# A change to a kernel

A Trainium2 kernel in raw Bass. Each change is traced through the code before it is run; then its result is given, and at the end why.

## The inputs

From the reference program:

~~~python
kernel_name = 'mk_macaron_d1_jaxref_r8_368061'
_drawn_inputs = setup_inputs
def setup_inputs(seed: int=0):
    np.random.seed(seed)
    _w = jnp.asarray
    def _L0_attn_setup():
        import jax, jax.numpy as jnp
        import numpy as np
        B, T, D = (8, 512, 128)
        def log_g(x):
            return jnp.where(x >= 0, jnp.log(jnp.maximum(x, 0) + 0.5), -jax.nn.softplus(-x))
        key = jax.random.key(seed)
        kx, kf, ki, kh = jax.random.split(key, 4)
        s = 1.0 / np.sqrt(D).astype(np.float32)
        return {'x': jax.random.normal(kx, (B, T, D), dtype=jnp.float32), 'Wf': jax.random.normal(kf, (D, D), dtype=jnp.float32) * s, 'Wi': jax.random.normal(ki, (D, D), dtype=jnp.float32) * s, 'Wh': jax.random.normal(kh, (D, D), dtype=jnp.float32) * s}
    _L0_attn_in = _L0_attn_setup()
    def _L0_ffn_setup():
        import jax, jax.numpy as jnp
        import numpy as np
        EPS = 1e-08
        def _ternary_linear(x, w):
            alpha = jnp.mean(jnp.abs(w))
            w_t = jnp.sign(w) * (jnp.abs(w) > 0.5 * alpha).astype(w.dtype)
            w_q = w + jax.lax.stop_gradient(w_t - w)
            d = x.shape[-1]
            rms = jnp.sqrt(jnp.sum(x * x, axis=-1, keepdims=True)) / jnp.sqrt(jnp.asarray(d, x.dtype))
            x_norm = x / (rms + EPS)
            return jnp.einsum('bsd,fd->bsf', x_norm, w_q)
        key = jax.random.key(seed)
        k1, k2, k3 = jax.random.split(key, 3)
        d_model, d_ff = (128, 512)
        B, S = (4, 512)
        x = jax.random.normal(k1, (B, S, d_model), dtype=jnp.float32)
        w_up = jax.random.normal(k2, (d_ff, d_model), dtype=jnp.float32) * 0.02
        w_down = jax.random.normal(k3, (d_model, d_ff), dtype=jnp.float32) * 0.02
        return {'x': x, 'w_up': w_up, 'w_down': w_down}
    _L0_ffn_in = _L0_ffn_setup()
    _d = {'L0_attn_x': _L0_attn_in['x'], 'L0_attn_Wf': _L0_attn_in['Wf'], 'L0_attn_Wi': _L0_attn_in['Wi'], 'L0_attn_Wh': _L0_attn_in['Wh'], 'L0_ffn_w_up': _L0_ffn_in['w_up'], 'L0_ffn_w_down': _L0_ffn_in['w_down']}
    _x0 = _d['L0_attn_x']
    _d['L0_attn_x'] = jax.random.normal(jax.random.fold_in(jax.random.key(seed), 1), (32, 256, 128), dtype=_x0.dtype)
    del _x0
    return _d
def setup_inputs(seed=0):
    import zlib
    import numpy as np
    out = dict(_drawn_inputs(seed))
    spreads = {}
    factors = {}
    for name, (base, spread) in spreads.items():
        noise = np.random.default_rng([zlib.crc32(name.encode()), seed]).standard_normal(out[name].shape)
        drawn = base * np.exp(spread * noise) if base else spread * noise
        out[name] = jnp.asarray(drawn.astype(out[name].dtype))
    for name, factor in factors.items():
        out[name] = (out[name] * factor).astype(out[name].dtype)
    return out
~~~

## The kernel

This version passes the check below.

~~~python
from contextlib import ExitStack
import concourse.bass as bass
from concourse import mybir
F32 = mybir.dt.float32
F16 = mybir.dt.float16
BF16 = mybir.dt.bfloat16
ALU = mybir.AluOpType
ACT = mybir.ActivationFunctionType
AXIS = mybir.AxisListType
P = 128
TILES = 4
GT = TILES * P
LN_EPS = 1e-5
RMS_EPS = 1e-8
H_SPLIT = 0.5
XN_SPLIT = 4096.0
POOL_TILES = 2
BY_ACT = 4
HALF = P // 2
OFF_DIAGONAL = -float(2 ** 60)
def build_macaron(nc, x_in, w_f, w_i, w_h, w_up, w_down, x_out):
    batch, seq, d = x_in.shape
    dff = w_up.shape[0]
    chunks = dff // P
    tiles = batch * seq // P
    groups = tiles // TILES
    assert d == P and chunks == 4 and GT % seq == 0 and groups % 2 == 0
    x_src = x_in.rearrange("b s d -> (b s) d").rearrange("(n p) d -> p n d", p=P)
    x_dst = x_out.rearrange("b s d -> (b s) d").rearrange("(n p) d -> p n d", p=P)
    with ExitStack() as ctx:
        def sb(name, shape, dt=F32):
            return ctx.enter_context(nc.sbuf_tensor(name, shape, dt))
        def sem(name):
            return ctx.enter_context(nc.semaphore(name))
        X = sb("X", [P, tiles, d])
        ident = sb("ident", [P, P])
        ident16 = sb("ident16", [P, P], BF16)
        off_diag = sb("off_diag", [P, TILES, HALF], BF16)
        ones = sb("ones", [P, P])
        half = sb("half", [P, TILES, 3])
        minus_half = sb("minus_half", [P, TILES])
        up_raw = sb("up_raw", [P, chunks, d])
        down_raw = sb("down_raw", [P, dff])
        gate_raw = sb("gate_raw", [P, 3, d])
        magnitude = sb("magnitude", [P, 2, dff])
        signs = sb("signs", [P, 2, dff])
        abs_sum = sb("abs_sum", [P, 2])
        limit = sb("limit", [P, 2])
        up_w = sb("up_w", [P, dff], F16)
        down_w = sb("down_w", [P, chunks, d], F16)
        down_w_half = sb("down_w_half", [P, chunks, d], F16)
        gate_w = sb("gate_w", [P, 3, d])
        st = sb("st", [P, 3, 2, TILES, 6])
        mv = [sb(f"mv{l}", [P, tiles, 4]) for l in range(3)]
        neg_mean = [sb(f"neg_mean{l}", [P, tiles]) for l in range(3)]
        shift = [None, sb("shift1", [P, tiles]), sb("shift2", [P, 2 * TILES])]
        rstd1 = sb("rstd1", [P, tiles])
        scale = [sb("scale0", [P, tiles, 2]), None, sb("scale2", [P, tiles, 2])]
        var_eps = sb("var_eps", [P, 2, TILES])
        root = [sb(f"root{l}", [P, 2, TILES, 4]) for l in range(3)]
        den = [sb(f"den{l}", [P, 2, TILES, 2]) for l in range(3)]
        xn = sb("xn", [P, 2, TILES, d])
        xt_hi = sb("xt_hi", [P, 2, GT], F16)
        xt_lo = sb("xt_lo", [P, 2, GT], F16)
        h_hi = sb("h_hi", [P, 2, chunks, GT], F16)
        h_lo = sb("h_lo", [P, 2, chunks, GT], F16)
        square_junk = sb("square_junk", [P, 2, TILES, P], BF16)
        ssq = sb("ssq", [P, 2, TILES])
        rms = sb("rms", [P, 2, TILES])
        rms_den = sb("rms_den", [P, 4, TILES])
        y_scale = sb("y_scale", [P, 4, TILES])
        xt = sb("xt", [P, 2, GT])
        sig_h = sb("sig_h", [P, 2, GT])
        sig_i = sb("sig_i", [P, 2, GT])
        cand = sb("cand", [P, 2, GT])
        inject = sb("inject", [P, 2, GT])
        hidden = sb("hidden", [P, 2, GT])
        T = ctx.enter_context(nc.psum_tensor("T", [P, GT], F32))
        G = ctx.enter_context(nc.psum_tensor("G", [P, TILES, P], F32))
        U01 = ctx.enter_context(nc.psum_tensor("U01", [P, 2, GT], F32))
        U23 = ctx.enter_context(nc.psum_tensor("U23", [P, 2, GT], F32))
        Y = ctx.enter_context(nc.psum_tensor("Y", [P, 2, TILES, d], F32))
        U = [U01, U23]
        Z = [[U01[:, 0, :], U01[:, 1, :], U23[:, 0, :]],
             [U23[:, 1, :], Y[:, 0].rearrange("p t d -> p (t d)"), Y[:, 1].rearrange("p t d -> p (t d)")]]
        O = G
        def z(g):
            if g == 1:
                return [Z[1][0], Z[0][0], Z[0][1]]
            return [Z[0][0], Z[1][1], Z[0][2]] if g == 2 else Z[g % 2]
        LAST = 2 * groups - 1
        scaled = cand[:, 0, :].rearrange("p (t d) -> p t d", d=d)
        def gram_of(F):
            return T[:].rearrange("p (t e) -> p t e", e=P) if F == LAST else G
        def down_tile(F, t):
            return U01[:, t // 2, t % 2 * d:(t % 2 + 1) * d] if F == LAST else Y[:, F % 2, t, :]
        total = [G[:, 0, 0:1], U23[:, 1, 0:1]]
        x_loaded = [sem(f"x_loaded{g}") for g in range(groups)]
        x_stored = sem("x_stored")
        w_up_loaded, w_down_loaded, w_gate_loaded = sem("w_up_loaded"), sem("w_down_loaded"), sem("w_gate_loaded")
        consts_set, ident_zero, floor_set = sem("consts_set"), sem("ident_zero"), sem("floor_set")
        wsum_done, wtotal_done, limit_done = sem("wsum_done"), sem("wtotal_done"), sem("limit_done")
        mask_done = sem("mask_done")
        signs_done, ternary_done = sem("signs_done"), sem("ternary_done")
        w_turned, gate_taken = sem("w_turned"), sem("gate_taken")
        var_first, den_first, xn_first = sem("var_first"), sem("den_first"), sem("xn_first")
        stats_done = [sem(f"stats_done{l}") for l in range(3)]
        mv_done = [sem(f"mv_done{l}") for l in range(3)]
        var_set = [sem(f"var_set{l}") for l in range(3)]
        root_done = [sem(f"root_done{l}") for l in range(3)]
        den_done = [sem(f"den_done{l}") for l in range(3)]
        rstd_done = [sem(f"rstd_done{l}") for l in range(3)]
        shift_done = [None, sem("shift_done1"), sem("shift_done2")]
        xn_act_ready = sem("xn_act_ready")
        xn_ready, xt_ready, xt_taken, hi_ready = sem("xn_ready"), sem("xt_ready"), sem("xt_taken"), sem("hi_ready")
        up_ready, gelu_done = sem("up_ready"), sem("gelu_done")
        h_hi_done, h_lo_done, w_halved = sem("h_hi_done"), sem("h_lo_done"), sem("w_halved")
        gram_done, ssq_done, rms_ready = sem("gram_done"), sem("ssq_done"), sem("rms_ready")
        rms_den_done, y_scale_done = sem("rms_den_done"), sem("y_scale_done")
        down_done, ffn_added, last_added = sem("down_done"), sem("ffn_added"), sem("last_added")
        scaled_done, pool_added, rows_added = sem("scaled_done"), sem("pool_added"), sem("rows_added")
        last_down = sem("last_down")
        gate_ready, sig_done, cand_done = sem("gate_ready"), sem("sig_done"), sem("cand_done")
        inject_done, scan_done = sem("inject_done"), sem("scan_done")
        turned_back, rnn_added = sem("turned_back"), sem("rnn_added")
        block = ctx.enter_context(nc.Block())
        def cols(g, n=TILES):
            return slice(g * TILES, g * TILES + n)
        def rides_with(F):
            l, k = (0, F) if F < groups else (2, F - groups)
            return (l, k + 5) if k + 5 < groups else None
        def rider(l, g):
            return None if g < 5 else g - 5 if l == 0 else g - 5 + groups
        alone = [F for F in range(2 * groups) if not rides_with(F)]
        def rstd(l, c):
            return rstd1[:, c:c + 1] if l == 1 else scale[l][:, c, 0:1]
        def y_factor(F, t):
            if not rides_with(F):
                return y_scale[:, F % 4, t:t + 1]
            l, g = rides_with(F)
            return scale[l][:, g * TILES + t, 1:2]
        def y_ready(engine, F):
            if rides_with(F):
                l, g = rides_with(F)
                engine.wait_ge(rstd_done[l], g + 1)
            else:
                engine.wait_ge(y_scale_done, alone.index(F) + 1)
        def by_both(n):
            return groups + 2 <= n <= 2 * groups
        def of_ffn(F):
            return F % groups
        def diagonal_by_max(F):
            return F >= 2 * groups - 4 or F == groups - 2
        def last_tile_late(F):
            return 1 <= F < groups - 2 or groups < F < 2 * groups - 5
        def up_within_down(F):
            return 2 * groups - 4 <= F < LAST
        @block.sync
        def _(sp):
            for g in range(groups):
                sp.dma_start(X[:, cols(g), :], x_src[:, cols(g), :]).then_inc(x_loaded[g], 16)
                if g == 1:
                    sp.dma_start(up_raw[:], w_up.rearrange("(c p) d -> p c d", p=P)).then_inc(w_up_loaded, 16)
                    sp.dma_start(down_raw[:], w_down).then_inc(w_down_loaded, 16)
                    for n, w in enumerate((w_h, w_i, w_f)):
                        sp.dma_start(gate_raw[:, n, :], w).then_inc(w_gate_loaded, 16)
            for g in range(groups - 2):
                sp.wait_ge(ffn_added, groups + g + 1)
                sp.dma_start(x_dst[:, cols(g), :], X[:, cols(g), :]).then_inc(x_stored, 16)
            sp.wait_ge(last_added, 1)
            sp.dma_start(x_dst[:, tiles - 4:tiles - 2, :], X[:, tiles - 4:tiles - 2, :]).then_inc(x_stored, 16)
            sp.wait_ge(pool_added, 1)
            sp.dma_start(x_dst[:, tiles - 8:tiles - 6, :], X[:, tiles - 8:tiles - 6, :]).then_inc(x_stored, 16)
            sp.wait_ge(rows_added, 1)
            sp.dma_start(x_dst[:, tiles - 6:tiles - 4, :], X[:, tiles - 6:tiles - 4, :]).then_inc(x_stored, 16)
            sp.wait_ge(x_stored, 16 * (groups + 2))
        @block.gpsimd
        def _(pool):
            eng = nc.gpsimd
            eng.memset(ident[:], 0.0).then_inc(ident_zero, 1)
            eng.memset(ones[:], 1.0).then_inc(consts_set, 1)
            eng.memset(half[:], 0.5).then_inc(consts_set, 1)
            eng.memset(minus_half[:], -0.5).then_inc(consts_set, 1)
            pool.wait_ge(ident_zero, 1)
            eng.affine_select(out=ident[:], in_=ident[:], compare_op=ALU.not_equal, fill=1.0, base=0,
                              pattern=[[-1, P]], channel_multiplier=1).then_inc(consts_set, 1)
            def gram_constants():
                eng.memset(ident16[:], 0.0).then_inc(ident_zero, 1)
                eng.memset(off_diag[:], OFF_DIAGONAL).then_inc(ident_zero, 1)
                pool.wait_ge(ident_zero, 3)
                eng.affine_select(out=ident16[:], in_=ident16[:], compare_op=ALU.not_equal, fill=1.0, base=0,
                                  pattern=[[-1, P]], channel_multiplier=1).then_inc(consts_set, 1)
                for n in range(2):
                    eng.affine_select(out=off_diag[:], in_=off_diag[:], compare_op=ALU.not_equal, fill=0.0, base=-n * HALF,
                                      pattern=[[0, TILES], [-1, HALF]], channel_multiplier=1).then_inc(mask_done, 1)
                    pool.wait_ge(mask_done, n + 1)
            def ln_moments(l, g):
                pool.wait_ge(mv_done[l], g + 1)
                eng.tensor_scalar(mv[l][:, cols(g), 2], mv[l][:, cols(g), 1], RMS_EPS ** 2, LN_EPS * RMS_EPS ** 2,
                                  ALU.mult, ALU.add).then_inc(var_set[l], 1)
                eng.tensor_scalar(neg_mean[l][:, cols(g)], mv[l][:, cols(g), 0], -1.0, 1.0,
                                  ALU.mult, ALU.mult).then_inc(var_set[l], 1)
            def ln_roots(l, g):
                F = rider(l, g)
                w = 2 if F is None else 3
                pool.wait_ge(var_set[l], 2 * (g if l == 0 else g + 1))
                if F is not None:
                    pool.wait_ge(ssq_done, F + 1)
                eng.tensor_tensor(root[l][:, g % 2, :, 0:w], mv[l][:, cols(g), 1:1 + w], half[:, :, 0:w],
                                  ALU.pow).then_inc(root_done[l], 1)
                pool.wait_ge(root_done[l], g + 1)
                if F is None:
                    eng.tensor_tensor(den[l][:, g % 2, :, 0], root[l][:, g % 2, :, 0], root[l][:, g % 2, :, 1],
                                      ALU.add).then_inc(den_done[l], 1)
                else:
                    pool.wait_ge(floor_set, 2)
                    eng.tensor_tensor(den[l][:, g % 2], root[l][:, g % 2, :, 0::2], root[l][:, g % 2, :, 1::2],
                                      ALU.add).then_inc(den_done[l], 1)
            def first_roots():
                pool.wait_ge(var_first, 1)
                eng.tensor_tensor(root[0][:, 0, :, 0:2], mv[0][:, cols(0), 1:3], half[:, :, 0:2], ALU.pow).then_inc(root_done[0], 1)
            def rnn_scales(g):
                pool.wait_ge(var_set[1], 2 * (g + 1))
                eng.tensor_tensor(rstd1[:, cols(g)], var_eps[:, g % 2, :], minus_half[:],
                                  ALU.pow).then_inc(rstd_done[1], 1)
                pool.wait_ge(rstd_done[1], g + 1)
                eng.tensor_tensor(shift[1][:, cols(g)], neg_mean[1][:, cols(g)], rstd1[:, cols(g)],
                                  ALU.mult).then_inc(shift_done[1], 1)
            def norm(n):
                l, g = divmod(n, groups)
                pool.wait_ge(rstd_done[l], g + 1)
                if n >= 2:
                    pool.wait_ge(xt_ready, n - 1)
                for t in range(POOL_TILES if by_both(n) else TILES):
                    c = g * TILES + t
                    m = eng.tensor_scalar(xn[:, n % 2, t, :], X[:, c, :], neg_mean[l][:, c:c + 1], rstd(l, c),
                                          ALU.add, ALU.mult)
                m.then_inc(xn_ready, 1)
            def rms_step(F):
                par = F % 2
                pool.wait_ge(ssq_done, F + 1)
                eng.tensor_tensor(rms[:, par, :], ssq[:, par, :], half[:, :, 0], ALU.pow).then_inc(rms_ready, 1)
                pool.wait_ge(rms_ready, alone.index(F) + 1)
                eng.tensor_scalar(rms_den[:, F % 4, :], rms[:, par, :], 2.0 / dff ** 0.5, 2.0 * H_SPLIT * RMS_EPS,
                                  ALU.mult, ALU.add).then_inc(rms_den_done, 1)
            def inject_step(g):
                pool.wait_ge(cand_done, g + 1)
                pool.wait_ge(sig_done, 3 * g + 2)
                if g >= 2:
                    pool.wait_ge(scan_done, g - 1)
                eng.tensor_tensor(inject[:, g % 2, :], sig_i[:, g % 2, :], cand[:, g % 2, :], ALU.mult).then_inc(inject_done, 1)
            gram_constants()
            for l in (0, 2):
                eng.memset(root[l][:, :, :, 3], 2.0 * H_SPLIT * RMS_EPS).then_inc(floor_set, 1)
            first_roots()
            ln_roots(0, 1)
            norm(1)
            ln_roots(0, 2)
            for g in range(2, 4):
                ln_moments(0, g + 1)
                norm(g)
                ln_roots(0, g + 1)
            norm(4)
            ln_moments(0, 5)
            ln_roots(0, 5)
            ln_moments(0, 6)
            for s in range(3, groups + 12):
                k, r = s, s - groups
                if k < groups - 3:
                    ln_roots(0, k + 3)
                elif k < groups:
                    rms_step(k - 2)
                if r != 1:
                    norm(s + 2)
                if r == 0:
                    rms_step(groups - 2)
                if r >= 0:
                    inject_step(r)
                if r == 0:
                    norm(s + 3)
                if r == 1:
                    rms_step(groups - 1)
                if s >= 12:
                    rnn_scales(s - 12)
                if k + 4 < groups:
                    ln_moments(0, k + 4)
            norm(2 * groups - 2)
            inject_step(groups - 4)
            norm(2 * groups - 1)
            ln_roots(2, 0)
            inject_step(groups - 3)
            norm(2 * groups)
            inject_step(groups - 2)
            ln_roots(2, 1)
            inject_step(groups - 1)
            norm(2 * groups + 1)
            ln_roots(2, 2)
            for q in range(groups):
                if 3 <= q < groups - 3:
                    ln_roots(2, q + 3)
                elif groups - 3 <= q:
                    rms_step(groups + q - 2)
                if q + 2 < groups:
                    norm(2 * groups + q + 2)
                if q < 3:
                    ln_roots(2, q + 3)
                if q < groups - 4:
                    ln_moments(2, q + 4)
            rms_step(2 * groups - 2)
            rms_step(2 * groups - 1)
            pool.wait_ge(scaled_done, 1)
            eng.tensor_tensor(X[:, tiles - 8:tiles - 6, :], X[:, tiles - 8:tiles - 6, :], scaled[:, 0:2, :], ALU.add).then_inc(pool_added, 1)
        @block.scalar
        def _(act):
            eng = nc.scalar
            act.preload_act_table(ACT.Gelu)
            def weight_magnitude(n):
                act.wait_ge(w_turned, n + 1)
                eng.activation(magnitude[:, n, :], Y[:, n].rearrange("p t d -> p (t d)"), ACT.Abs,
                               accum_out=abs_sum[:, n:n + 1]).then_inc(wsum_done, 1)
            def weight_signs(n):
                eng.activation(signs[:, n, :], Y[:, n].rearrange("p t d -> p (t d)"), ACT.Sign).then_inc(signs_done, 1)
            def high_part(F):
                n = F if F < groups else F + groups
                act.wait_ge(xt_ready, n + 1)
                if F >= 2:
                    act.wait_ge(up_ready, 2 * F - 2)
                eng.mul(xt_hi[:, F % 2, :], T[:], XN_SPLIT).then_inc(hi_ready, 1)
            def rnn_moments(g):
                act.wait_ge(mv_done[1], g + 1)
                if g >= 2:
                    act.wait_ge(rstd_done[1], g - 1)
                eng.activation(var_eps[:, g % 2, :], mv[1][:, cols(g), 1], ACT.Copy, bias=LN_EPS).then_inc(var_set[1], 1)
                eng.mul(neg_mean[1][:, cols(g)], mv[1][:, cols(g), 0], -1.0).then_inc(var_set[1], 1)
            def last_moments(g):
                act.wait_ge(mv_done[2], g + 1)
                eng.activation(mv[2][:, cols(g), 2], mv[2][:, cols(g), 1], ACT.Copy, bias=LN_EPS * RMS_EPS ** 2,
                               scale=RMS_EPS ** 2).then_inc(var_set[2], 1)
                eng.mul(neg_mean[2][:, cols(g)], mv[2][:, cols(g), 0], -1.0).then_inc(var_set[2], 1)
            def norm_tile(n, t):
                l, g = divmod(n, groups)
                act.wait_ge(shift_done[l], g + 1)
                act.wait_ge(xt_ready, n - 1)
                c = g * TILES + t
                eng.activation(xn[:, n % 2, t, :], X[:, c, :], ACT.Identity, bias=shift[l][:, c:c + 1],
                               scale=rstd(l, c)).then_inc(xn_act_ready, 1)
            def gelu(F, part):
                act.wait_ge(up_ready, 2 * F + part + 1)
                eng.activation(U[part][:], U[part][:], ACT.Gelu, scale=1.0 / XN_SPLIT).then_inc(gelu_done, 1)
            def h_high(F, part):
                act.wait_ge(gelu_done, 2 * F + part + 1)
                if F >= 2:
                    act.wait_ge(down_done, F - 1)
                eng.mul(h_hi[:, F % 2, 2 * part:2 * part + 2, :], U[part][:], H_SPLIT).then_inc(h_hi_done, 1)
            def scale_rows(F):
                y_ready(act, F)
                act.wait_ge(down_done, F + 1)
                for t in range(TILES):
                    m = eng.activation(scaled[:, t, :], down_tile(F, t), ACT.Identity, scale=y_factor(F, t))
                m.then_inc(scaled_done, 1)
            def gelu_chunk(c):
                if c == 0:
                    act.wait_ge(up_ready, 2 * LAST + 2)
                eng.activation(U[1][:, c, :], U[1][:, c, :], ACT.Gelu, scale=1.0 / XN_SPLIT).then_inc(gelu_done, 1)
            def h_high_chunk(c):
                act.wait_ge(gelu_done, 2 * LAST + 2 + c)
                eng.mul(h_hi[:, LAST % 2, 2 + c, :], U[1][:, c, :], H_SPLIT).then_inc(h_hi_done, 1)
            def copy_turned(g):
                act.wait_ge(xt_ready, groups + g + 1)
                if g >= 2:
                    act.wait_ge(gate_ready, 3 * (g - 1))
                eng.copy(xt[:, g % 2, :], T[:]).then_inc(xt_taken, 1)
            def gate(g, n):
                act.wait_ge(gate_ready, 3 * g + n + 1)
                if n == 1 and g >= 2:
                    act.wait_ge(inject_done, g - 1)
                out = (sig_h[:, g % 2, :], sig_i[:, g % 2, :], z(g)[2])[n]
                eng.activation(out, z(g)[n], ACT.Sigmoid).then_inc(sig_done, 1)
            def turned(n):
                if groups <= n < 2 * groups:
                    copy_turned(n - groups)
                elif n < 3 * groups:
                    high_part(n if n < groups else n - groups)
            def sum_squares(F):
                act.wait_ge(gram_done, F + 1)
                if not rides_with(F) and alone.index(F) >= 2:
                    act.wait_ge(rms_ready, alone.index(F) - 1)
                for t in range(TILES):
                    if rides_with(F):
                        l, g = rides_with(F)
                        m = eng.activation(square_junk[:, F % 2, t, 0:HALF], G[:, t, 0:HALF], ACT.Relu, scale=4.0 / dff,
                                           accum_out=mv[l][:, g * TILES + t, 3:4])
                    else:
                        m = eng.activation(square_junk[:, F % 2, t, 0:HALF], G[:, t, 0:HALF], ACT.Relu,
                                           accum_out=ssq[:, F % 2, t:t + 1])
                m.then_inc(ssq_done, 1)
            def ffn(F, n_next):
                gelu(F, 0)
                turned(n_next)
                h_high(F, 0)
                if F < LAST:
                    gelu(F, 1)
                    h_high(F, 1)
                else:
                    for c in range(2):
                        gelu_chunk(c)
                        h_high_chunk(c)
                if F not in (0, groups) and not diagonal_by_max(F - 1):
                    sum_squares(F - 1)
            weight_magnitude(0)
            weight_signs(0)
            high_part(0)
            weight_magnitude(1)
            weight_signs(1)
            act.wait_ge(w_turned, 3)
            eng.copy(gate_w[:], G[:, 0:3, :]).then_inc(gate_taken, 1)
            ffn(0, 1)
            for k in range(1, groups):
                ffn(k, k + 1)
                if 11 <= k < groups - 1:
                    rnn_moments(k - 11)
            act.preload_act_table(ACT.Sigmoid)
            gate(0, 0)
            turned(groups + 1)
            gate(0, 1)
            norm_tile(groups + 2, 2)
            norm_tile(groups + 2, 3)
            gate(0, 2)
            gate(1, 0)
            turned(groups + 2)
            rnn_moments(4)
            norm_tile(groups + 3, 2)
            gate(1, 1)
            norm_tile(groups + 3, 3)
            gate(1, 2)
            sum_squares(groups - 1)
            rnn_moments(5)
            for r in range(2, groups - 2):
                turned(groups + r + 1)
                norm_tile(groups + r + 2, 2)
                gate(r, 0)
                gate(r, 1)
                norm_tile(groups + r + 2, 3)
                gate(r, 2)
                if r + 4 < groups:
                    rnn_moments(r + 4)
                if r >= 11:
                    last_moments(r - 11)
            turned(2 * groups - 1)
            gate(groups - 2, 0)
            gate(groups - 2, 1)
            norm_tile(2 * groups, 2)
            norm_tile(2 * groups, 3)
            gate(groups - 2, 2)
            gate(groups - 1, 0)
            turned(2 * groups)
            last_moments(3)
            gate(groups - 1, 1)
            gate(groups - 1, 2)
            act.preload_act_table(ACT.Gelu)
            gelu(groups, 0)
            h_high(groups, 0)
            turned(2 * groups + 1)
            gelu(groups, 1)
            h_high(groups, 1)
            for k in range(1, groups):
                ffn(groups + k, 2 * groups + k + 1)
            scale_rows(LAST - 1)
            act.wait_ge(last_added, 2)
            eng.dma_start(x_dst[:, tiles - 2:tiles, :], X[:, tiles - 2:tiles, :]).then_inc(x_stored, 16)
        @block.tensor
        def _(pe):
            def weight_total(n):
                pe.wait_ge(wsum_done, n + 1)
                pe.matmul(total[n], ones[:], abs_sum[:, n:n + 1], start=True, stop=True).then_inc(wtotal_done, 1)
            def turn_first():
                for t in range(TILES):
                    pe.wait_ge(xn_first, t + 1)
                    m = pe.transpose(T[:, t * P:(t + 1) * P], xn[:, 0, t, :], ident[:])
                m.then_inc(xt_ready, 1)
            def turn(n):
                pe.wait_ge(xn_ready, n)
                if by_both(n):
                    pe.wait_ge(xn_act_ready, 2 * (n - groups - 1))
                pe.wait_ge(xt_taken, n)
                for t in range(TILES):
                    m = pe.transpose(T[:, t * P:(t + 1) * P], xn[:, n % 2, t, :], ident[:])
                m.then_inc(xt_ready, 1)
            def up(F, part):
                n = F if F < groups else F + groups
                if part == 0:
                    pe.wait_ge(xt_taken, n + 1)
                if F == 0:
                    pe.wait_ge(ternary_done, 1)
                elif F == groups:
                    pe.wait_ge(sig_done, 3 * groups - 4 + 2 * part)
                    pe.wait_ge(cand_done, groups - 1 + part)
                    if part == 1:
                        pe.wait_ge(scan_done, groups - 1)
                else:
                    pe.wait_ge(h_lo_done, 2 * F + part - 1)
                for c in range(2):
                    f0 = (2 * part + c) * P
                    pe.matmul(U[part][:, c, :], up_w[:, f0:f0 + P], xt_hi[:, F % 2, :], start=True, stop=False)
                    m = pe.matmul(U[part][:, c, :], up_w[:, f0:f0 + P], xt_lo[:, F % 2, :], start=False, stop=True)
                m.then_inc(up_ready, 1)
            def gram(F):
                pe.wait_ge(h_lo_done, 2 * F + 2)
                if F == 0:
                    pe.wait_ge(consts_set, 5)
                    pe.wait_ge(mask_done, 2)
                    pe.wait_ge(gate_taken, 1)
                elif F == groups:
                    pe.wait_ge(rnn_added, groups)
                if F >= 1:
                    pe.wait_ge(ssq_done, F)
                mask(F)
                for t in range(TILES):
                    for c in range(chunks):
                        m = products(F, t, c, t == TILES - 1 and c == chunks - 1)
                m.then_inc(gram_done, 1)
            def mask(F):
                for n in range(2):
                    pe.matmul(gram_of(F)[n * HALF:(n + 1) * HALF, :, 0:HALF], ident16[:, n * HALF:(n + 1) * HALF], off_diag[:],
                              start=True, stop=False, tile_position=(0, n * HALF))
            def products(F, t, c, last):
                for right in (h_hi, h_lo):
                    for n in range(2):
                        e = slice(t * P + n * HALF, t * P + (n + 1) * HALF)
                        m = pe.matmul(gram_of(F)[n * HALF:(n + 1) * HALF, t, 0:HALF], h_hi[:, F % 2, c, e], right[:, F % 2, c, e],
                                      start=False, stop=last and right is h_lo, tile_position=(0, n * HALF))
                return m
            def last_gram(c):
                pe.wait_ge(h_lo_done, 2 * LAST + max(c, 1))
                if c == 0:
                    mask(LAST)
                for t in range(TILES):
                    m = products(LAST, t, c, t == TILES - 1 and c == chunks - 1)
                if c == chunks - 1:
                    m.then_inc(gram_done, 1)
            def down(F, rows=range(TILES)):
                par = F % 2
                if F == 0:
                    pe.wait_ge(w_halved, 1)
                if 2 <= F < LAST and 0 in rows:
                    pe.wait_ge(ffn_added, F - 1)
                for t in rows:
                    for c in range(chunks):
                        for part, w in ((h_hi, down_w), (h_lo, down_w_half)):
                            m = pe.matmul(down_tile(F, t), part[:, par, c, t * P:(t + 1) * P], w[:, c, :],
                                          start=(c == 0 and part is h_hi), stop=(c == chunks - 1 and part is h_lo))
                    if F == LAST and t % 2 == 1:
                        m.then_inc(last_down, 1)
                if TILES - 1 in rows and F < LAST:
                    m.then_inc(down_done, 1)
            def gate(g, n):
                if n == 0:
                    pe.wait_ge(xt_taken, groups + g + 1)
                if g == 0:
                    pe.wait_ge(h_lo_done, 2 * groups - 1 if n < 2 else 2 * groups)
                elif g == 1:
                    if n == 0:
                        pe.wait_ge(h_lo_done, 2 * groups)
                    elif n == 1:
                        pe.wait_ge(cand_done, 1)
                    else:
                        pe.wait_ge(sig_done, 2)
                elif g == 2:
                    if n == 0:
                        pe.wait_ge(sig_done, 5)
                    elif n == 1:
                        pe.wait_ge(ffn_added, groups - 1)
                    else:
                        pe.wait_ge(scan_done, 1)
                elif g == 3:
                    if n == 0:
                        pe.wait_ge(cand_done, 2)
                    elif n == 1:
                        pe.wait_ge(sig_done, 8)
                    else:
                        pe.wait_ge(ffn_added, groups)
                elif n == 0:
                    pe.wait_ge(cand_done, g - 1)
                    pe.wait_ge(sig_done, 3 * (g - 1))
                    pe.wait_ge(scan_done, g - 1)
                pe.matmul(z(g)[n], gate_w[:, n, :], xt[:, g % 2, :], start=True, stop=True).then_inc(gate_ready, 1)
            def turn_back(g):
                pe.wait_ge(scan_done, g + 1)
                if g == 0:
                    pe.wait_ge(ssq_done, groups)
                else:
                    pe.wait_ge(rnn_added, g)
                for t in range(TILES):
                    m = pe.transpose(O[:, t, :], hidden[:, g % 2, t * P:(t + 1) * P], ident[:])
                m.then_inc(turned_back, 1)
            def keep_busy(out, n):
                for _ in range(n):
                    pe.matmul(out, ones[:], ones[:], start=True, stop=True)
            pe.wait_ge(consts_set, 4)
            keep_busy(U01[:, 0, 0:P], 13)
            pe.wait_ge(w_up_loaded, 16)
            for c in range(chunks):
                m = pe.transpose(Y[:, 0, c, :], up_raw[:, c, :], ident[:])
            m.then_inc(w_turned, 1)
            keep_busy(U01[:, 0, 0:P], 3)
            weight_total(0)
            turn_first()
            pe.wait_ge(w_down_loaded, 16)
            for c in range(chunks):
                m = pe.transpose(Y[:, 1, c, :], down_raw[:, c * P:(c + 1) * P], ident[:])
            m.then_inc(w_turned, 1)
            pe.wait_ge(w_gate_loaded, 48)
            pe.wait_ge(limit_done, 1)
            for n in range(3):
                m = pe.transpose(G[:, n, :], gate_raw[:, n, :], ident[:])
            m.then_inc(w_turned, 1)
            up(0, 0)
            weight_total(1)
            turn(1)
            pe.wait_ge(limit_done, 2)
            up(0, 1)
            keep_busy(Y[:, 0, 0, :], 7)
            for k in range(1, groups):
                up(k, 0)
                turn(k + 1)
                if last_tile_late(k - 2):
                    down(k - 2, [TILES - 1])
                up(k, 1)
                gram(k - 1)
                down(k - 1, range(TILES - 1) if last_tile_late(k - 1) else range(TILES))
            turn(groups + 1)
            for n in range(3):
                gate(0, n)
            gate(1, 0)
            turn(groups + 2)
            gate(1, 1)
            gate(1, 2)
            gram(groups - 1)
            down(groups - 1)
            turn_back(0)
            for r in range(2, groups - 1):
                turn(groups + r + 1)
                for n in range(3):
                    gate(r, n)
                if r < groups - 2:
                    turn_back(r - 1)
            gate(groups - 1, 0)
            turn(2 * groups)
            gate(groups - 1, 1)
            gate(groups - 1, 2)
            up(groups, 0)
            turn_back(groups - 3)
            up(groups, 1)
            turn_back(groups - 2)
            turn(2 * groups + 1)
            pe.wait_ge(sig_done, 3 * groups - 1)
            keep_busy(Y[:, 0, 0, :], 4)
            up(groups + 1, 0)
            turn_back(groups - 1)
            for k in range(1, groups):
                if k > 1 and not up_within_down(groups + k - 1):
                    up(groups + k, 0)
                if k + 1 < groups:
                    turn(2 * groups + k + 1)
                if last_tile_late(groups + k - 2):
                    down(groups + k - 2, [TILES - 1])
                up(groups + k, 1)
                gram(groups + k - 1)
                if up_within_down(groups + k):
                    down(groups + k - 1, range(0, 2))
                    up(groups + k + 1, 0)
                    down(groups + k - 1, range(2, TILES))
                elif k < groups - 1:
                    down(groups + k - 1, range(TILES - 1) if last_tile_late(groups + k - 1) else range(TILES))
            down(LAST - 1, [0])
            last_gram(0)
            last_gram(1)
            last_gram(2)
            down(LAST - 1, [1])
            last_gram(3)
            down(LAST - 1, [2, 3])
            down(LAST)
        @block.vector
        def _(dve):
            vec = nc.vector
            def weight_limit(n):
                dve.wait_ge(wtotal_done, n + 1)
                vec.tensor_scalar(limit[:, n:n + 1], total[n], 0.5 / (dff * d), None, ALU.mult).then_inc(limit_done, 1)
            def ternary(n):
                dve.wait_ge(signs_done, n + 1)
                dve.wait_ge(limit_done, n + 1)
                out = down_w[:].rearrange("p c d -> p (c d)") if n else up_w[:]
                vec.scalar_tensor_tensor(out=out, in0=magnitude[:, n, :], scalar=limit[:, n:n + 1], in1=signs[:, n, :],
                                         op0=ALU.is_gt, op1=ALU.mult).then_inc(ternary_done, 1)
            def stats(l, g, part=range(TILES)):
                dve.wait_ge(x_loaded[g], 16)
                for t in part:
                    m = vec.bn_stats(st[:, l, g % 2, t, :], X[:, g * TILES + t, :])
                if TILES - 1 in part:
                    m.then_inc(stats_done[l], 1)
            def mean_var(l, g):
                dve.wait_ge(stats_done[l], g + 1)
                for t in range(TILES):
                    m = vec.bn_aggr(mv[l][:, g * TILES + t, 0:2], st[:, l, g % 2, t, :])
                m.then_inc(mv_done[l], 1)
            def scales(l, g):
                dve.wait_ge(den_done[l], g if l == 0 else g + 1)
                if rider(l, g) is None:
                    vec.reciprocal(scale[l][:, cols(g), 0], den[l][:, g % 2, :, 0]).then_inc(rstd_done[l], 1)
                else:
                    vec.reciprocal(scale[l][:, cols(g), :], den[l][:, g % 2]).then_inc(rstd_done[l], 1)
            def shift_last(g):
                dve.wait_ge(rstd_done[2], g + 1)
                vec.tensor_tensor(shift[2][:, cols(g)], neg_mean[2][:, cols(g)], scale[2][:, cols(g), 0],
                                  ALU.mult).then_inc(shift_done[2], 1)
            def first_variances():
                dve.wait_ge(mv_done[0], 1)
                vec.tensor_scalar(mv[0][:, cols(0), 2], mv[0][:, cols(0), 1], RMS_EPS ** 2, LN_EPS * RMS_EPS ** 2,
                                  ALU.mult, ALU.add).then_inc(var_first, 1)
            def early_moments(g):
                dve.wait_ge(mv_done[0], g + 1)
                vec.tensor_scalar(mv[0][:, cols(g), 2], mv[0][:, cols(g), 1], RMS_EPS ** 2, LN_EPS * RMS_EPS ** 2,
                                  ALU.mult, ALU.add).then_inc(var_set[0], 1)
                vec.tensor_scalar(neg_mean[0][:, cols(g)], mv[0][:, cols(g), 0], -1.0, None, ALU.mult).then_inc(var_set[0], 1)
            def first_norm():
                dve.wait_ge(root_done[0], 1)
                vec.tensor_tensor(den[0][:, 0, :, 0], root[0][:, 0, :, 0], root[0][:, 0, :, 1],
                                  ALU.add).then_inc(den_first, 1)
                dve.wait_ge(den_first, 1)
                vec.reciprocal(scale[0][:, cols(0), 0], den[0][:, 0, :, 0]).then_inc(rstd_done[0], 1)
                dve.wait_ge(rstd_done[0], 1)
                for t in range(TILES):
                    vec.tensor_scalar(xn[:, 0, t, :], X[:, t, :], mv[0][:, t, 0:1], rstd(0, t),
                                      ALU.subtract, ALU.mult).then_inc(xn_first, 1)
            def low_part(F):
                dve.wait_ge(hi_ready, F + 1)
                vec.scalar_tensor_tensor(out=xt_lo[:, F % 2, :], in0=T[:], scalar=XN_SPLIT, in1=xt_hi[:, F % 2, :],
                                         op0=ALU.mult, op1=ALU.subtract).then_inc(xt_taken, 1)
            def h_low(F, part):
                dve.wait_ge(h_hi_done, 2 * F + part + 1)
                vec.scalar_tensor_tensor(out=h_lo[:, F % 2, 2 * part:2 * part + 2, :], in0=h_hi[:, F % 2, 2 * part:2 * part + 2, :],
                                         scalar=-1.0 / H_SPLIT, in1=U[part][:], op0=ALU.mult, op1=ALU.add).then_inc(h_lo_done, 1)
            def halve_down():
                dve.wait_ge(ternary_done, 2)
                vec.tensor_scalar(down_w_half[:], down_w[:], H_SPLIT, None, ALU.mult).then_inc(w_halved, 1)
            def h_low_chunk(c):
                dve.wait_ge(h_hi_done, 2 * LAST + 2 + c)
                vec.scalar_tensor_tensor(out=h_lo[:, LAST % 2, 2 + c, :], in0=h_hi[:, LAST % 2, 2 + c, :],
                                         scalar=-1.0 / H_SPLIT, in1=U[1][:, c, :], op0=ALU.mult, op1=ALU.add).then_inc(h_lo_done, 1)
            def sum_squares(F):
                dve.wait_ge(gram_done, F + 1)
                dve.wait_ge(rms_ready, alone.index(F) - 1)
                vec.tensor_reduce(ssq[:, F % 2, :], gram_of(F)[:, :, 0:HALF], AXIS.X, ALU.max).then_inc(ssq_done, 1)
            def scale_y(F):
                dve.wait_ge(rms_den_done, alone.index(F) + 1)
                vec.reciprocal(y_scale[:, F % 4, :], rms_den[:, F % 4, :]).then_inc(y_scale_done, 1)
            def add_ffn(F, rows=range(TILES)):
                y_ready(dve, F)
                if F < LAST:
                    dve.wait_ge(down_done, F + 1)
                for t in rows:
                    if F == LAST:
                        dve.wait_ge(last_down, t // 2 + 1)
                    xt_ = X[:, of_ffn(F) * TILES + t, :]
                    m = vec.scalar_tensor_tensor(out=xt_, in0=down_tile(F, t), scalar=y_factor(F, t), in1=xt_,
                                                 op0=ALU.mult, op1=ALU.add)
                    if F == LAST and t % 2 == 1:
                        m.then_inc(last_added, 1)
                if F < LAST and TILES - 1 in rows:
                    m.then_inc(ffn_added, 1)
            def add_scaled_rows():
                dve.wait_ge(scaled_done, 1)
                vec.tensor_tensor(X[:, tiles - 6:tiles - 4, :], scaled[:, 2:4, :], X[:, tiles - 6:tiles - 4, :],
                                  ALU.add).then_inc(rows_added, 1)
            def candidate(g):
                dve.wait_ge(sig_done, 3 * g + 1)
                if g >= 2:
                    dve.wait_ge(inject_done, g - 1)
                vec.scalar_tensor_tensor(out=cand[:, g % 2, :], in0=z(g)[0], scalar=0.5, in1=sig_h[:, g % 2, :],
                                         op0=ALU.add, op1=ALU.max).then_inc(cand_done, 1)
            def scan(g):
                dve.wait_ge(inject_done, g + 1)
                dve.wait_ge(sig_done, 3 * g + 3)
                if g >= 2:
                    dve.wait_ge(turned_back, g - 1)
                for b in range(GT // seq):
                    part = slice(b * seq, (b + 1) * seq)
                    m = vec.tensor_tensor_scan(hidden[:, g % 2, part], z(g)[2][:, part], inject[:, g % 2, part],
                                               0.5, ALU.mult, ALU.add)
                m.then_inc(scan_done, 1)
            def add_rnn(g):
                dve.wait_ge(turned_back, g + 1)
                vec.tensor_tensor(X[:, cols(g), :], O[:], X[:, cols(g), :], ALU.add).then_inc(rnn_added, 1)
            later = [(l, g, t) for l in (1, 2) for g in range(groups) for t in range(TILES)]
            def later_stats(s):
                room = 0 if s < groups - 9 else 1 if s < groups - 5 else 5 if groups - 4 <= s < groups else 4
                for _ in range(min(room, len(later))):
                    l, g, t = later.pop(0)
                    if t == 0:
                        dve.wait_ge(ffn_added if l == 1 else rnn_added, g + 1)
                    m = vec.bn_stats(st[:, l, g % 2, t, :], X[:, g * TILES + t, :])
                    if t == TILES - 1:
                        m.then_inc(stats_done[l], 1)
                        mean_var(l, g)
            def in_halves(E):
                return rides_with(E) and E % groups >= 2
            def finish_ffn(E):
                if in_halves(E):
                    add_ffn(E, range(2, TILES))
                    return
                if not rides_with(E):
                    scale_y(E)
                if E == LAST - 2:
                    scale_y(E + 1)
                add_ffn(E)
            stats(0, 0)
            mean_var(0, 0)
            first_variances()
            stats(0, 1)
            mean_var(0, 1)
            early_moments(1)
            first_norm()
            weight_limit(0)
            ternary(0)
            scales(0, 1)
            low_part(0)
            stats(0, 2)
            mean_var(0, 2)
            early_moments(2)
            weight_limit(1)
            stats(0, 3)
            mean_var(0, 3)
            low_part(1)
            scales(0, 2)
            h_low(0, 0)
            ternary(1)
            h_low(0, 1)
            halve_down()
            stats(0, 4)
            mean_var(0, 4)
            scales(0, 3)
            low_part(2)
            h_low(1, 0)
            stats(0, 5, range(3))
            h_low(1, 1)
            stats(0, 5, [3])
            mean_var(0, 5)
            scales(0, 4)
            stats(0, 6)
            mean_var(0, 6)
            for k in range(2, groups):
                if k + 1 < groups:
                    low_part(k + 1)
                h_low(k, 0)
                if 3 < k < groups - 3:
                    scales(0, k + 3)
                if in_halves(k - 2):
                    add_ffn(k - 2, range(2))
                h_low(k, 1)
                if k <= 3:
                    scales(0, k + 3)
                if diagonal_by_max(k - 1):
                    sum_squares(k - 1)
                if k + 5 < groups:
                    stats(0, k + 5)
                    mean_var(0, k + 5)
                if k == groups - 1:
                    finish_ffn(k - 2)
                    candidate(0)
                    later_stats(k)
                else:
                    later_stats(k)
                    finish_ffn(k - 2)
            scan(0)
            candidate(1)
            finish_ffn(groups - 2)
            later_stats(groups + 1)
            scan(1)
            add_rnn(0)
            finish_ffn(groups - 1)
            candidate(2)
            later_stats(groups + 2)
            add_rnn(1)
            for s in range(groups + 3, 2 * groups - 2):
                r = s - groups
                scan(r - 1)
                candidate(r)
                later_stats(s)
                add_rnn(r - 1)
            scales(2, 0)
            shift_last(0)
            scan(groups - 3)
            candidate(groups - 2)
            later_stats(2 * groups - 2)
            scan(groups - 2)
            low_part(groups)
            candidate(groups - 1)
            scales(2, 1)
            add_rnn(groups - 3)
            scan(groups - 1)
            h_low(groups, 0)
            low_part(groups + 1)
            scales(2, 2)
            add_rnn(groups - 2)
            h_low(groups, 1)
            add_rnn(groups - 1)
            later_stats(2 * groups)
            scales(2, 3)
            for q in range(1, groups):
                s, F = 2 * groups + q, groups + q
                if q == 2:
                    scales(2, q + 2)
                if F < LAST:
                    low_part(F + 1)
                h_low(F, 0)
                if 2 < q < groups - 3:
                    scales(2, q + 3)
                if in_halves(F - 2):
                    add_ffn(F - 2, range(2))
                if F < LAST:
                    h_low(F, 1)
                    if q == 2:
                        scales(2, q + 3)
                    if diagonal_by_max(F - 1):
                        sum_squares(F - 1)
                else:
                    h_low_chunk(0)
                    sum_squares(F - 1)
                    h_low_chunk(1)
                    sum_squares(F)
                later_stats(s)
                if q >= 2:
                    finish_ffn(F - 2)
            finish_ffn(LAST)
            add_scaled_rows()
def kernel(**inputs):
    import numpy as np
    import concourse.bacc as bacc
    from concourse.bass_utils import run_bass_kernel_spmd as run
    names = ["L0_attn_x", "L0_attn_Wf", "L0_attn_Wi", "L0_attn_Wh", "L0_ffn_w_up", "L0_ffn_w_down"]
    nc = bacc.Bacc("TRN2", target_bir_lowering=False, num_devices=1)
    arrays, args = {}, []
    for name in names:
        a = np.ascontiguousarray(inputs[name])
        arrays[f"in_{name}"] = a
        args.append(nc.dram_tensor(f"in_{name}", a.shape, mybir.dt.from_np(a.dtype), kind="ExternalInput").ap())
    out = nc.dram_tensor("out_x", arrays["in_L0_attn_x"].shape, F32, kind="ExternalOutput").ap()
    build_macaron(nc, *args, out)
    return run(nc, [arrays], core_ids=[0]).results[0]["out_x"]
~~~

## The check

Each version is built for the chip and then run in the instruction-level simulator with its race detector on. The run must end, and the outputs must be finite and agree with the reference within bounds. A version can fail by a data race, a semaphore race, a deadlock, NaN or inf, wrong values, a read of memory that it has not written, or a refusal by the build. The simulator fills memory that was never written with NaN and refuses most reads of bytes that still belong to an earlier tile.

## Change 1, to the kernel above

~~~diff
--- before.py
+++ after.py
@@ -93,7 +93,7 @@
         def gram_of(F):
             return T[:].rearrange("p (t e) -> p t e", e=P) if F == LAST else G
         def down_tile(F, t):
-            return U01[:, t // 2, t % 2 * d:(t % 2 + 1) * d] if F == LAST else Y[:, F % 2, t, :]
+            return U[t // 2][:, t % 2, 0:d] if F == LAST else Y[:, F % 2, t, :]
         total = [G[:, 0, 0:1], U23[:, 1, 0:1]]
         x_loaded = [sem(f"x_loaded{g}") for g in range(groups)]
         x_stored = sem("x_stored")
@@ -549,7 +549,7 @@
                         for part, w in ((h_hi, down_w), (h_lo, down_w_half)):
                             m = pe.matmul(down_tile(F, t), part[:, par, c, t * P:(t + 1) * P], w[:, c, :],
                                           start=(c == 0 and part is h_hi), stop=(c == chunks - 1 and part is h_lo))
-                    if F == LAST and t % 2 == 1:
+                    if F == LAST:
                         m.then_inc(last_down, 1)
                 if TILES - 1 in rows and F < LAST:
                     m.then_inc(down_done, 1)
@@ -760,7 +760,7 @@
                     dve.wait_ge(down_done, F + 1)
                 for t in rows:
                     if F == LAST:
-                        dve.wait_ge(last_down, t // 2 + 1)
+                        dve.wait_ge(last_down, t + 1)
                     xt_ = X[:, of_ffn(F) * TILES + t, :]
                     m = vec.scalar_tensor_tensor(out=xt_, in0=down_tile(F, t), scalar=y_factor(F, t), in1=xt_,
                                                  op0=ALU.mult, op1=ALU.add)
@@ -794,7 +794,9 @@
             later = [(l, g, t) for l in (1, 2) for g in range(groups) for t in range(TILES)]
             def later_stats(s):
                 room = 0 if s < groups - 9 else 1 if s < groups - 5 else 5 if groups - 4 <= s < groups else 4
-                for _ in range(min(room, len(later))):
+                later_tiles(room)
+            def later_tiles(n):
+                for _ in range(min(n, len(later))):
                     l, g, t = later.pop(0)
                     if t == 0:
                         dve.wait_ge(ffn_added if l == 1 else rnn_added, g + 1)
@@ -852,6 +854,8 @@
                 if k + 1 < groups:
                     low_part(k + 1)
                 h_low(k, 0)
+                if k == 2:
+                    stats(0, k + 5, range(3))
                 if 3 < k < groups - 3:
                     scales(0, k + 3)
                 if in_halves(k - 2):
@@ -861,9 +865,15 @@
                     scales(0, k + 3)
                 if diagonal_by_max(k - 1):
                     sum_squares(k - 1)
+                if k == 2:
+                    finish_ffn(k - 2)
+                    stats(0, k + 5, [3])
+                elif k + 5 < groups:
+                    stats(0, k + 5)
                 if k + 5 < groups:
-                    stats(0, k + 5)
                     mean_var(0, k + 5)
+                if k == 2:
+                    continue
                 if k == groups - 1:
                     finish_ffn(k - 2)
                     candidate(0)
@@ -913,6 +923,8 @@
                 if F < LAST:
                     low_part(F + 1)
                 h_low(F, 0)
+                if q == 2:
+                    later_tiles(3)
                 if 2 < q < groups - 3:
                     scales(2, q + 3)
                 if in_halves(F - 2):
@@ -928,9 +940,13 @@
                     sum_squares(F - 1)
                     h_low_chunk(1)
                     sum_squares(F)
-                later_stats(s)
-                if q >= 2:
+                if q == 2:
                     finish_ffn(F - 2)
+                    later_tiles(1)
+                else:
+                    later_stats(s)
+                    if q > 2:
+                        finish_ffn(F - 2)
             finish_ffn(LAST)
             add_scaled_rows()
 def kernel(**inputs):
~~~

### Trace

1. The hunks, with tiles = 32·256/128 = 64, groups = 16, LAST = 31.
 - `down_tile`: for F = 31 the four outputs move from U01 (two per bank) to `U[t // 2][:, t % 2, 0:d]`, one per bank over U01 and U23.
 - `down`: `last_down` rises after every tile of F = 31 (4 increments, formerly 2).
 - `add_ffn`: the wait becomes `last_down` ≥ t+1.
 - `later_stats` is split; its loop becomes `later_tiles(n)`.
 - First vector loop, k = 2: three tiles of `stats(0, 7)` move between the two `h_low` calls, `finish_ffn(0)` moves before tile 3, and a `continue` is added.
 - Second vector loop, q = 2: three later tiles go after `h_low(18, 0)`, and the last one after `finish_ffn(16)`.

2. Layout of the new outputs. U01 and U23 are [P, 2, 512] F32, so each middle index is one 2 KiB bank. The new places are t0: U01 bank 0, t1: U01 bank 1, t2: U23 bank 0, t3: U23 bank 1, each using 128 of 512 columns. PSUM is T 1 + G 1 + U01 2 + U23 2 + Y 2 = 8 banks, unchanged. `U` is assigned above the definition of `down_tile`. The operand shape is [128, 128], as before.

3. Does down(31) overwrite U23 while the F = 31 activations still read it? Readers and writers of U23 for F = 31 are up(31, 1), `gelu_chunk(c)`, `h_high_chunk(c)` and `h_low_chunk(c)`. `h_lo_done` reaches 62 after F = 30, 63 at `h_low(31, 0)`, 64 at `h_low_chunk(0)`, 65 at `h_low_chunk(1)`. On the tensor queue `last_gram(3)` comes before `down(LAST)` and executes `pe.wait_ge(h_lo_done, 2 * LAST + max(c, 1))` = 65. The last increment is on the vector instruction that reads U23 bank 1. That instruction waited for `h_hi_done` ≥ 2·31+2+1 = 65, the increment of `h_high_chunk(1)`, which itself waited for `gelu_done` ≥ 65. So the scalar reads and writes of bank 1 are finished too. Bank 0 closes in the same way one count lower. Count check: `h_hi_done` is 62 + 1 + 2 = 65, in agreement.

4. The U01 banks: `h_low(31, 0)` is the last reader and raises `h_lo_done` to 63, below the 65 already waited for. No later `up` exists, because `up_within_down(F)` is true only for F < 31 and its last inner call is up(31, 0), long before.

5. Can vector read a bank while TensorE writes it? Vector reads t after `last_down` ≥ t+1, while TensorE may be writing t+1, t+2 or t+3. With one tile per bank these are always other banks, and the PSUM rules of the Trainium skill make different banks safe. Formerly two tiles shared a bank, which is why the wait went by pairs. The increment sits on the tile's last matmul, and the skill states that matmuls complete in program order, so count t+1 means tile t is complete.

6. Accumulation flags: the first h_hi matmul of each tile has start and clears its own bank. No other group is open in U01 or U23. The grams of F = 31 live in T, and down(30) lives in Y[:, 0]. Each tile's 8 matmuls write the same columns, so the first overwrites and the rest add.

7. `last_down` has TensorE as its only incrementer and vector as its only waiter, with values 1, 2, 3, 4 against waits 1, 2, 3, 4. `last_added` still rises at t = 1 and t = 3, so sync (≥ 1) and scalar (≥ 2) get the same meaning. Vector is a strict FIFO, and its stores cover the pairs as before.

8. Now k = 2. Old vector order: low_part(3), h_low(2,0), h_low(2,1), scales(0,5), stats(0,7), mean_var(0,7), later_stats(2), finish_ffn(0). New: low_part(3), h_low(2,0), stats(0,7) tiles 0-2, h_low(2,1), scales(0,5), finish_ffn(0), stats tile 3, mean_var(0,7). The `continue` drops later_stats(2), whose room is 0 because 2 < 7, and the second finish_ffn(0). Nothing is lost or done twice.

9. Can finish_ffn(0) now block mean_var(0,7) in a cycle? `rides_with(0)` = (0, 5), so it waits `rstd_done[0]` ≥ 6: first_norm 1 plus scales 1 to 5 gives 6, just issued. It waits `down_done` ≥ 1. low_part(3) already needed `hi_ready` 4, hence `xt_ready` 4, hence turn(3), which is issued after down(0) at k = 1 on the tensor queue. scales(0,5) needs GpSimd's ln_roots(0,5), placed before any ln_moments(0,7). There is no cycle.

10. The early stats(0,7) writes slot 1 of `st`, last read by mean_var(0,5) on the same queue. mean_var(0,6) lies between and waits `stats_done[0]` ≥ 7. The slot's data is complete when mean_var(0,7) waits for 8, whose only increment is on tile 3, issued after tiles 0-2. `x_loaded[7]` comes from unconditional loads and is waited for in both calls. add_ffn(0) touches X group 0, while the stats read group 7.

11. q = 2: how many later tiles are gone? k = 7..10 give 4, k = 11 gives 4, k = 12..15 give 20: 28. s = 17, 18: 36. s = 19..29: 80. s = 30, 32: 88. q = 1: 92. So q = 2 begins at index 92 = (2, 7, 0), aligned to a group. Three tiles then one tile finish group 7 and run mean_var(2,7). The wait `rnn_added` ≥ 8 was met earlier, since all 16 add_rnn calls precede the loop. Slot 1 of `st` was last read for g = 5.

12. finish_ffn(16) waits `rstd_done[2]` ≥ 6 (scales 0 to 5, the last two in this trip) and `down_done` ≥ 17. low_part(19) already implied turn(35), which follows down(16). GpSimd needs mean_var(2,7) only at its q = 3, after ln_roots(2,5). At q = 1 the else branch runs later_stats and no finish, as before. For q > 2 the order is unchanged.

13. Forecast: no fault was found. The riskiest new access is down(31) writing U23, and it is closed by the wait for `h_lo_done` 65 in `last_gram(3)`. The version should pass.

Verdict before the run: it passes the check (chance of passing: 93 in 100).

### Result

The version passed the check. It also gave the right result on a Trainium2 chip.

## Why change 1 passed

A near version failed with a data race:

~~~text
PsumBankConflict: PSUM bank conflict (core 0): DVE READ(U01) and the earlier PE WRITE(U01) both use PSUM bank 2, partitions 0-31, and nothing orders them: the earlier instruction is PE instruction #3720 and engine DVE is only synchronized with PE instructions through #3712.
Prior Instruction I-5822 :  PE Matmult out=[dt.float32@U01_set+128:[[1024, 128], [1, 128]]] in=[dt.float16@down_w_half_set+384:[[512, 128], [1, 128]], dt.float16@h_lo_set+3712:[[4096, 128], [1, 128]]] start_tensor_calc=False stop_tensor_calc=True tile_size=(128, 128) tile_position=(0, 0)  update:S[last_down]++1
[cut]
~~~

From that version to this one:

~~~diff
--- before.py
+++ after.py
@@ -94,5 +94,5 @@
             return T[:].rearrange("p (t e) -> p t e", e=P) if F == LAST else G
         def down_tile(F, t):
-            return U01[:, t // 2, t % 2 * d:(t % 2 + 1) * d] if F == LAST else Y[:, F % 2, t, :]
+            return U[t // 2][:, t % 2, 0:d] if F == LAST else Y[:, F % 2, t, :]
         total = [G[:, 0, 0:1], U23[:, 1, 0:1]]
         x_loaded = [sem(f"x_loaded{g}") for g in range(groups)]
~~~

The riskiest place is the tail of `down(LAST)`: TensorE writes tile t+1 while VectorE reads tile t, now released one tile at a time by `dve.wait_ge(last_down, t + 1)`. `return U[t // 2][:, t % 2, 0:d]` keeps it right by giving each of the four tiles its own PSUM bank.

The near version has the per-tile wait but the old layout, two tiles in one bank of U01. The printed write at `U01_set+128`, with `h_lo_set+3712` (2048 + 3·512 + 128), is the last matmul of tile 1. VectorE is synchronized only through #3712, eight instructions before #3720. A tile takes 4·2 = 8 matmuls, so the unordered read is likely tile 0's, in the same bank at other columns.

The deciding rule is in the Trainium skill's PSUM page and the message: two engines on one bank and partition quadrant need ordering, whatever the columns. The original kernel had the shared bank too, but `last_down` rose only on odd t and the wait was `t // 2 + 1`, so both tiles were complete before the first read.

Moving tiles 2 and 3 into U23 is safe because `last_gram(3)` waits for `h_lo_done` 65, after `h_low_chunk(1)`. This version ran correctly on a chip; no chip run of the near version is shown.

The trace in hindsight. The forecast was right. Step 5 decided it, naming both the separate banks and why the former wait went by pairs; step 3 closed the new writes to U23 with counts 62, 63, 64, 65, which recount correctly. Index 92 = (2, 7, 0) in step 11 and both `rstd_done` counts of 6 in steps 9 and 12 also hold. The pass settles the doubts over the moved `finish_ffn` calls, with no deadlock. No step rested on left-out lines.

To carry over. When a wait is refined from a pair of PSUM tiles to single tiles, check that a tile being read and the next tile being written lie in different banks, since disjoint columns of one bank do not suffice. If the tiles move to a new bank, count the wait that covers that bank's last readers.
